# A change to a kernel

A Trainium2 kernel in Tile for eight cores. Each change is traced through the code before it is run; then its result is given, and at the end why.

## The inputs

From the reference program:

~~~python
kernel_name = 'mk_adj_preln_d1_adj_1024_567e30'
_drawn_inputs = setup_float32
def setup_float32(seed: int = 0):
    np.random.seed(seed)
    _w = jnp.asarray
    def _rec_inputs():
        import jax
        import jax.numpy as jnp
        _gk = jax.random.key(0)
        x = -0.0003929 + 0.9999 * jax.random.normal(jax.random.fold_in(_gk, 1), (32, 512, 1024), jnp.float32)
        _a = jax.random.bernoulli(jax.random.fold_in(_gk, 2), 0.0625, (512, 512))
        _a = jnp.logical_or(_a, jnp.swapaxes(_a, -1, -2))
        _a = jnp.logical_or(_a, jnp.eye(512, dtype=bool))
        _af = _a.astype(jnp.float32)
        _af = _af * jax.random.uniform(jax.random.fold_in(_gk, 3), (512, 512), jnp.float32, 0.05, 0.198159)
        adj = _af
        return x, adj
    x, adj = _rec_inputs()
    def _L0_gnn_setup():
        import jax, jax.numpy as jnp
        import numpy as np
        NEG_SLOPE = 0.01
        key = jax.random.key(0)
        k1, k2, k3, k4, k5 = jax.random.split(key, 5)
        B, C, N, O = (32, 512, 1024, 512)
        x = jax.random.normal(k1, (B, C, N), dtype=jnp.float32)
        wq = jax.random.normal(k2, (C,), dtype=jnp.float32) * (1.0 / np.sqrt(C))
        wk = jax.random.normal(k3, (C,), dtype=jnp.float32) * (1.0 / np.sqrt(C))
        wm = jax.random.normal(k4, (O, C), dtype=jnp.float32) * (1.0 / np.sqrt(C))
        bm = jax.random.normal(k5, (O,), dtype=jnp.float32) * 0.01
        return {'x': x, 'wq': wq, 'wk': wk, 'wm': wm, 'bm': bm}
    _L0_gnn_all = _L0_gnn_setup()
    _L0_gnn_in = {k: v for k, v in _L0_gnn_all.items() if k in ('wq', 'wk', 'bm', )}
    del _L0_gnn_all
    return {
        "x": x,
        "adj": adj,
        "L0_gnn_wq": _L0_gnn_in["wq"],
        "L0_gnn_wk": _L0_gnn_in["wk"],
        "L0_gnn_bm": _L0_gnn_in["bm"],
    }
def setup_float32(seed=0):
    import zlib
    import numpy as np
    out = dict(_drawn_inputs(seed))
    spreads = {}
    factors = {'L0_gnn_wq': 8.0, 'L0_gnn_wk': 8.0, 'L0_gnn_bm': 8.0}
    for name, (base, spread) in spreads.items():
        noise = np.random.default_rng([zlib.crc32(name.encode()), seed]).standard_normal(out[name].shape)
        drawn = base * np.exp(spread * noise) if base else spread * noise
        out[name] = jnp.asarray(drawn.astype(out[name].dtype))
    for name, factor in factors.items():
        out[name] = (out[name] * factor).astype(out[name].dtype)
    return out
def setup_inputs():
    return {k: jnp.asarray(v).astype(jnp.bfloat16) for k, v in setup_float32(0).items()}
~~~

## The kernel

This version passes the check below.

~~~python
import concourse.bass as bass
from concourse import mybir, masks
from concourse.libnrt import (TRN2_NUM_CORES_PER_NODE as NODE, PhysicalAddress,
    get_dma_mask_from_physical, logical_to_physical_core_id)
BF = mybir.dt.bfloat16
F32 = mybir.dt.float32
ET = mybir.EngineType
ALU = mybir.AluOpType
ACT = mybir.ActivationFunctionType
AX = mybir.AxisListType
NB = 4
SLOTS = 3
def input_shard_spec():
    return {"x": (("core_a", "core_b", "hbm"), None, None)}
def route(arm, src, dst):
    base = arm.logical - arm.logical % 8
    node4 = arm.node_id_4 & 1
    ps = logical_to_physical_core_id(base + src, node4, trn_type="TRN2")
    pd = logical_to_physical_core_id(base + dst, node4, trn_type="TRN2")
    pa = PhysicalAddress.from_phys(pd)
    return pa.rid, pa.pnc, get_dma_mask_from_physical(ps, pd)
class Rot:
    def __init__(self, tiles):
        self.t, self.i = tiles, 0
    def __call__(self):
        r = self.t[self.i % len(self.t)]
        self.i += 1
        return r
def kernel(tc, ins, outs):
    nc = tc.nc
    x, adj, out = ins["x"], ins["adj"], outs[0]
    wq, wk, bm = ins["L0_gnn_wq"], ins["L0_gnn_wk"], ins["L0_gnn_bm"]
    V, S, T = nc.vector, nc.scalar, nc.tensor
    with tc.sbuf_pool(name="sbuf", bufs=1) as pool, tc.psum_pool(name="ps", bufs=1) as pp, tc.manual_schedule(engines={ET.PE, ET.DVE, ET.Activation, ET.SP}):
        def sb(name, shape, dt=BF):
            return pool.tile(shape, dt, name=name)
        xt = [sb(f"xt{b}", [128, 4, 1024]) for b in range(NB)]
        adjn = sb("adjn", [128, 4, 512])
        wrow = sb("wrow", [12, 128])
        land = [[sb(f"land{s}_{k}", [128, 1024]) for k in range(SLOTS)] for s in range(1, 8)]
        for j in range(4):
            nc.sync.dma_start(out=xt[0][:, j, :], in_=x[0].rearrange("(j p) n -> p j n", p=128)[:, j, :])
        S.preload_act_table_set("natural_log_exp_and_others")
        for i, w in enumerate((wq, wk, bm)):
            nc.sync.dma_start(out=wrow[4 * i:4 * i + 4, :], in_=w.rearrange("(j p) -> j p", p=128))
        nc.sync.dma_start(out=adjn[:], in_=adj.rearrange("(j p) c -> p j c", p=128))
        for b in range(1, NB):
            nc.sync.dma_start(out=xt[b][:], in_=x[b].rearrange("(j p) n -> p j n", p=128))
        warm = sb("warm", [128, 512])
        V.memset(warm[:], 0.0)
        ident = sb("ident", [128, 128], F32)
        identb = sb("identb", [128, 128])
        sel = sb("sel", [128, 4, 128])
        selt = sb("selt", [128, 4], F32)
        ones = sb("ones", [1, 128], F32)
        comb = sb("comb", [128, 128])
        epst = sb("epst", [128, 1], F32)
        masks.make_identity(nc, ident[:])
        nc.gpsimd.memset(ones[:], 1.0)
        nc.gpsimd.memset(comb[:], 1.0 / 32)
        nc.gpsimd.memset(epst[:], 1e-5)
        V.tensor_copy(out=identb[:], in_=ident[:])
        def consts():
            for jj in range(4):
                V.tensor_reduce(out=selt[:, jj:jj + 1], in_=ident[:, jj:jj + 109:36], axis=AX.X, op=ALU.add)
            V.tensor_copy(out=sel[:], in_=selt[:, :, None].broadcast_to([128, 4, 128]))
        P = [pp.tile([128, 512], F32, name=f"bank{i}") for i in range(8)]
        rot = Rot(P)
        adjT = sb("adjT", [128, 4, 512])
        wT = sb("wT", [128, 12], F32)
        def prep(j):
            p = P[4 + j]
            for oo in range(4):
                T.matmul(p[:, 128 * oo:128 * oo + 128], adjn[:, oo, 128 * j:128 * j + 128], identb[:], start=True, stop=True)
        def prep_sc(j, act):
            d = D[0]
            if act:
                S.activation(out=d["adjs"][:, j, :], in_=P[4 + j][:], func=ACT.Copy, scale=d["rs"][:, j:j + 1])
            else:
                V.tensor_scalar(out=d["adjs"][:, j, :], in0=P[4 + j][:], scalar1=d["rs"][:, j:j + 1], scalar2=None, op0=ALU.mult)
        def prep_ev(j, act):
            if act:
                S.activation(out=adjT[:, j, :], in_=P[4 + j][:], func=ACT.Copy)
            else:
                V.tensor_copy(out=adjT[:, j, :], in_=P[4 + j][:])
        def prep_w():
            T.matmul(P[3][:, 0:12], wrow[:], identb[0:12, 0:12], start=True, stop=True)
            V.tensor_copy(out=wT[:], in_=P[3][:, 0:12])
        D = []
        for par in range(2):
            D.append(dict(
                h=sb(f"h{par}", [128, 4, 1024]), adjs=sb(f"adjs{par}", [128, 4, 512]),
                ws=sb(f"ws{par}", [128, 4, 2]), GT=sb(f"GT{par}", [128, 8, 512]),
                E=sb(f"E{par}", [128, 8, 1024]), st=sb(f"st{par}", [128, 4, 2, 6], F32),
                mv=sb(f"mv{par}", [128, 4, 2], F32), rs=sb(f"rs{par}", [128, 4], F32),
                qk=sb(f"qk{par}", [128, 8, 2], F32), qm=sb(f"qm{par}", [128, 4], F32),
                nk=sb(f"nk{par}", [128, 8], F32), d=sb(f"d{par}", [128, 8], F32),
                t=sb(f"t{par}", [128, 16], F32), r=sb(f"r{par}", [128, 8], F32),
                cw=sb(f"cw{par}", [128, 8, 32]), cf=sb(f"cf{par}", [128, 8], F32),
                nm=sb(f"nm{par}", [128, 1], F32),
                uvx=sb(f"uvx{par}", [128, 4, 32]), uvT=sb(f"uvT{par}", [128, 128]),
                u=sb(f"u{par}", [128, 1024]), v=sb(f"v{par}", [128, 1024]),
            ))
            nc.gpsimd.memset(D[par]["uvx"][:], 0.0)
        zs = sb("zs", [128, 1024])
        rz = sb("rz", [128, 1024], F32)
        tmp = Rot([sb(f"tmp{i}", [128, 1024]) for i in range(3)])
        ru = Rot([sb(f"ru{i}", [128, 1024]) for i in range(4)])
        def stat(b, j):
            d, X = D[b % 2], xt[b]
            for k in range(2):
                V.bn_stats(out=d["st"][:, j, k, :], in_=X[:, j, 512 * k:512 * k + 512])
            V.bn_aggr(out=d["mv"][:, j, :], in_=d["st"][:, j, :, :])
        def statk(b, j):
            d, X = D[b % 2], xt[b]
            for k in range(2):
                V.bn_stats(out=d["st"][:, j, k, :], in_=X[:, j, 512 * k:512 * k + 512])
        def aggr(b, j):
            d = D[b % 2]
            V.bn_aggr(out=d["mv"][:, j, :], in_=d["st"][:, j, :, :])
        def stat_act(b, j):
            d, X, w = D[b % 2], xt[b], tmp()
            S.activation(out=w[:], in_=X[:, j, :], func=ACT.Identity, scale=1.0 / 1024, accum_out=d["mv"][:, j, 0:1])
            S.activation(out=d["nm"][:], in_=d["mv"][:, j, 0:1], func=ACT.Copy, scale=-1.0 / 32)
            S.activation(out=w[:], in_=X[:, j, :], func=ACT.Square, scale=1.0 / 32, bias=d["nm"][:, 0:1], accum_out=d["mv"][:, j, 1:2])
        def hprime(b, j):
            d, X = D[b % 2], xt[b]
            V.tensor_scalar(out=d["h"][:, j, :], in0=X[:, j, :], scalar1=d["mv"][:, j, 0:1], scalar2=0.0, op0=ALU.subtract, op1=ALU.max)
        def rstd(b):
            d = D[b % 2]
            S.activation(out=d["rs"][:], in_=d["mv"][:, :, 1], func=ACT.Ln, bias=epst[:, 0:1])
            S.activation(out=d["rs"][:], in_=d["rs"][:], func=ACT.Exp, scale=-0.5)
        def scale_w(b):
            d = D[b % 2]
            V.tensor_tensor(out=d["ws"][:], in0=wT[:, 0:8].rearrange("p (i j) -> p j i", i=2), in1=d["rs"][:, :, None].broadcast_to([128, 4, 2]), op=ALU.mult)
        def scale_adj(b):
            d = D[b % 2]
            for j in range(4):
                V.tensor_scalar(out=d["adjs"][:, j, :], in0=adjT[:, j, :], scalar1=d["rs"][:, j:j + 1], scalar2=None, op0=ALU.mult)
        def qk(b, p):
            d = D[b % 2]
            for nj in range(8):
                for j in range(4):
                    T.matmul(p[:, 2 * nj:2 * nj + 2], d["h"][:, j, 128 * nj:128 * nj + 128], d["ws"][:, j, :], start=(j == 0), stop=(j == 3))
            V.tensor_reduce(out=d["qm"][:, 0:1], in_=p[:, 0:16:2], axis=AX.X, op=ALU.max)
            V.tensor_copy(out=d["qk"][:], in_=p[:, 0:16].rearrange("p (n i) -> p n i", i=2))
            V.tensor_scalar(out=d["nk"][:], in0=d["qk"][:, :, 1], scalar1=-1.0, scalar2=None, op0=ALU.mult)
        def qmax(b, p):
            d = D[b % 2]
            T.matmul(p[:, 128:256], d["qm"][:, 0:1].broadcast_to([128, 128]), ident[:], start=True, stop=True)
        def uv(b, p):
            d = D[b % 2]
            V.tensor_reduce(out=d["qm"][:, 1:2], in_=p[:, 128:256], axis=AX.X, op=ALU.max)
            V.tensor_scalar(out=d["t"][:, 0:8], in0=d["qk"][:, :, 1], scalar1=d["qm"][:, 1:2], scalar2=0.0, op0=ALU.add, op1=ALU.min)
            V.tensor_scalar(out=d["t"][:, 8:16], in0=d["nk"][:], scalar1=d["qm"][:, 1:2], scalar2=0.0, op0=ALU.subtract, op1=ALU.min)
            S.activation(out=d["uvx"][:, :, 0:16], in_=d["t"][:, None, :].broadcast_to([128, 4, 16]), func=ACT.Exp, scale=0.99)
            V.tensor_scalar(out=d["d"][:], in0=d["qk"][:, :, 0], scalar1=d["qm"][:, 1:2], scalar2=None, op0=ALU.subtract)
            S.activation(out=d["r"][:], in_=d["d"][:], func=ACT.Exp, scale=0.99)
            S.activation(out=d["cw"][:], in_=d["d"][:, :, None].broadcast_to([128, 8, 32]), func=ACT.Exp, scale=0.01)
        def cfc(b):
            d = D[b % 2]
            V.tensor_copy(out=d["cf"][:], in_=d["cw"][:, :, 0])
        def uvT(b, p=None):
            d = D[b % 2]
            p = p or rot()
            T.matmul(p[:, 256:384], d["uvx"][:].rearrange("p g k -> p (g k)"), identb[:], start=True, stop=True)
            V.tensor_copy(out=d["uvT"][:], in_=p[:, 256:384])
            cfc(b)
        def bcast(b, ps=None):
            d = D[b % 2]
            ps = ps or [rot() for _ in range(4)]
            for jj in range(4):
                for g in range(4):
                    T.matmul(ps[g][:, 128 * jj:128 * jj + 128], sel[32 * g:32 * g + 32, jj, :], d["uvT"][32 * g:32 * g + 32, :], start=True, stop=True, tile_position=(32 * g, 0))
            for g in range(4):
                w = d["u" if g < 2 else "v"][:, 512 * (g % 2):512 * (g % 2) + 512]
                if g == 2 or (g == 3 and b == 0):
                    V.tensor_copy(out=w, in_=ps[g][:])
                else:
                    S.activation(out=w, in_=ps[g][:], func=ACT.Copy)
        RU = {}
        def eact(b, j):
            d = D[b % 2]
            RU[b, j] = w = ru()
            S.activation(out=w[:], in_=d["u"][:], func=ACT.Copy, scale=d["r"][:, j:j + 1])
        def E(b, j):
            d = D[b % 2]
            if j % 2:
                if (b, j) not in RU:
                    eact(b, j)
                V.tensor_tensor(out=d["E"][:, j, :], in0=RU[b, j][:], in1=d["v"][:], op=ALU.max)
            else:
                V.scalar_tensor_tensor(out=d["E"][:, j, :], in0=d["u"][:], scalar=d["r"][:, j:j + 1], in1=d["v"][:], op0=ALU.mult, op1=ALU.max)
        def Gm(b, nj, p):
            d = D[b % 2]
            for j in range(4):
                T.matmul(p[:], d["h"][:, j, 128 * nj:128 * nj + 128], d["adjs"][:, j, :], start=(j == 0), stop=(j == 3))
        def Ge(b, nj, p):
            d = D[b % 2]
            S.activation(out=d["GT"][:, nj, :], in_=p[:], func=ACT.Copy, scale=d["cf"][:, nj:nj + 1])
        def Go(b, o, ps):
            d = D[b % 2]
            for hf in range(2):
                p = ps[hf]
                for q in range(4):
                    nj = 4 * hf + q
                    for j in range(4):
                        T.matmul(p[:, 128 * q:128 * q + 128], d["h"][:, j, 128 * nj:128 * nj + 128], d["adjs"][:, j, 128 * o:128 * o + 128], start=(j == 0), stop=(j == 3))
                for q in range(4):
                    nj = 4 * hf + q
                    S.activation(out=d["GT"][:, nj, 128 * o:128 * o + 128], in_=p[:, 128 * q:128 * q + 128], func=ACT.Copy, scale=d["cf"][:, nj:nj + 1])
        def Z(b, ps=None):
            d = D[b % 2]
            ps = ps or [rot(), rot()]
            for j in range(8):
                g = j % 4
                for k in range(2):
                    T.matmul(ps[k][32 * g:32 * g + 32, :], d["cw"][:, j, :], d["E"][:, j, 512 * k:512 * k + 512], start=(j < 4), stop=(j >= 4), tile_position=(0, 32 * g))
            for k in range(2):
                S.activation(out=zs[:, 512 * k:512 * k + 512], in_=ps[k][:], func=ACT.Copy)
        def Zc(b, ps=None):
            ps = ps or [rot(), rot()]
            for k in range(2):
                T.matmul(ps[k][:], comb[:], zs[:, 512 * k:512 * k + 512], start=True, stop=True)
                S.activation(out=rz[:, 512 * k:512 * k + 512], in_=ps[k][:], func=ACT.Ln)
            S.activation(out=rz[:], in_=rz[:], func=ACT.Exp, scale=-1.0)
        def oc(b, o, ps, js, ks=(0, 1)):
            d = D[b % 2]
            for j in js:
                for k in ks:
                    T.matmul(ps[k][:], d["GT"][:, j, 128 * o:128 * o + 128], d["E"][:, j, 512 * k:512 * k + 512], start=(j == 0), stop=(j == 7))
        pend = {}
        def ocm(b, o, ps, ks=(0, 1)):
            if (b, o) not in pend:
                pend[b, o] = tmp()
            w = pend[b, o]
            for k in ks:
                cs = slice(512 * k, 512 * k + 512)
                V.tensor_tensor(out=w[:, cs], in0=ps[k][:], in1=rz[:, cs], op=ALU.mult)
        def ocr(b, o):
            w = pend[b, o]
            S.activation(out=w[:], in_=w[:], func=ACT.Relu, bias=wT[:, 8 + o:9 + o])
        def oca(b, o):
            V.tensor_tensor(out=xt[b][:, o, :], in0=pend[b, o][:], in1=xt[b][:, o, :], op=ALU.add)
        def och(b, o, ps, k):
            cs = slice(512 * k, 512 * k + 512)
            w = tmp()
            V.tensor_tensor(out=w[:, 0:512], in0=ps[k][:], in1=rz[:, cs], op=ALU.mult)
            S.activation(out=w[:, 0:512], in_=w[:, 0:512], func=ACT.Relu, bias=wT[:, 8 + o:9 + o])
            V.tensor_tensor(out=xt[b][:, o, cs], in0=w[:, 0:512], in1=xt[b][:, o, cs], op=ALU.add)
        def heat(n, p):
            for i in range(n):
                T.matmul(p[:], warm[:, 0:128], warm[:], start=True, stop=True)
        R = range
        heat(10, P[0])
        statk(0, 0)
        statk(0, 1)
        stat_act(0, 2)
        aggr(0, 0)
        statk(0, 3)
        aggr(0, 1)
        aggr(0, 3)
        prep_w()
        for j in R(4):
            prep(j)
        rstd(0)
        for j in R(4):
            hprime(0, j)
            if j == 1:
                scale_w(0)
        for j in R(4):
            prep_sc(j, j >= 2)
        heat(3, P[0])
        qk(0, P[3])
        consts()
        heat(2, P[0])
        qmax(0, P[3])
        for j in R(4):
            prep_ev(j, True)
        uv(0, P[3])
        Gm(0, 0, P[0])
        heat(2, P[1])
        uvT(0, P[3])
        Ge(0, 0, P[0])
        heat(2, P[1])
        bcast(0, P[4:8])
        Gm(0, 1, P[1])
        Gm(0, 2, P[2])
        Ge(0, 1, P[1])
        eact(0, 1)
        E(0, 0)
        Gm(0, 3, P[0])
        Gm(0, 4, P[1])
        Ge(0, 2, P[2])
        eact(0, 3)
        E(0, 1)
        E(0, 2)
        Ge(0, 3, P[0])
        Gm(0, 5, P[2])
        Ge(0, 4, P[1])
        eact(0, 5)
        E(0, 3)
        E(0, 4)
        def mm(b, o, ps, i):
            d = D[b % 2]
            j, k = i // 2, i % 2
            T.matmul(ps[k][:], d["GT"][:, j, 128 * o:128 * o + 128], d["E"][:, j, 512 * k:512 * k + 512], start=(j == 0), stop=(j == 7))
        CH = [22, 17, 12]
        p0, p1, zz, c2 = P[4:6], P[6:8], P[0:2], P[2:4]
        prev, ne = None, 0
        def stats(n, mid=None):
            if n == 1:
                stat_act(n, 3)
            statk(n, 0)
            statk(n, 1)
            aggr(n, 0)
            if mid:
                mid()
            statk(n, 2)
            hprime(n, 0)
            aggr(n, 1)
            if n > 1:
                statk(n, 3)
            aggr(n, 2)
            if n > 1:
                aggr(n, 3)
            hprime(n, 1)
            hprime(n, 2)
            hprime(n, 3)
        for b in R(NB - 1):
            n = b + 1
            if b > 0:
                gb = [p0[0], p0[1], c2[1], zz[0], zz[1], c2[0], p0[0], p0[1]]
                for j in R(8):
                    Gm(b, j, gb[j])
                    Ge(b, j, gb[j])
                    if j == 0:
                        ocm(b - 1, 3, prev)
                    if j == 3:
                        ocr(b - 1, 3)
                    if ne < 8:
                        E(b, ne)
                        ne += 1
                p0, zz, c2 = [c2[1], zz[0]], [zz[1], c2[0]], [p0[0], p0[1]]
                Z(b, zz)
                stats(n, lambda: oca(b - 1, 3))
            tiny, p2, p3 = zz[0], [zz[1], c2[0]], p1
            sels = [p0[0], p0[1], c2[1], zz[0]]
            c = CH[b]
            hooks = {}
            def at(i, f, *args):
                hooks.setdefault(i, []).append((f, args))
            if b == 0:
                def g6():
                    Gm(0, 6, P[0])
                    Ge(0, 5, P[2])
                    eact(0, 7)
                    E(0, 5)
                def g7():
                    Gm(0, 7, P[1])
                    Ge(0, 6, P[0])
                    Ge(0, 7, P[1])
                    E(0, 6)
                    E(0, 7)
                at(4, g6)
                at(8, g7)
                at(8, stats, n)
                at(14, Z, b, zz)
                at(19, rstd, n)
                at(19, scale_w, n)
                at(21, Zc, b, c2)
                m0_, m1_ = 32, 37
            else:
                if b == 2:
                    at(4, rstd, n)
                at(5, Zc, b, c2)
                if b == 1:
                    at(6, rstd, n)
                at(6, scale_w, n)
                m0_, m1_ = (16, 32) if b == 1 else (17, 32)
            at(m0_, ocm, b, 0, p0)
            at(m0_ + 3, ocr, b, 0)
            at(m0_ + 6, oca, b, 0)
            at(m1_, ocm, b, 1, p1)
            at(m1_ + 3, ocr, b, 1)
            at(m1_ + 6, oca, b, 1)
            at(48, ocm, b, 2, p2)
            at(51, ocr, b, 2)
            at(55, oca, b, 2)
            at(c, qk, n, tiny)
            at(c + 4, qmax, n, tiny)
            at(c + 4, uv, n, tiny)
            at(c + 10, uvT, n, tiny)
            at(c + 10, scale_adj, n)
            sl = max(c + 14, m0_ + 6)
            at(sl, bcast, n, sels)
            at(sl, eact, n, 1)
            at(sl + 6, eact, n, 3)
            at(sl + 10, eact, n, 5)
            t = sl + 3
            ne = 0
            while t < 62 and ne < 8:
                at(t, E, n, ne)
                t += (5 if ne % 2 == 0 else 2)
                ne += 1
            for i in R(64):
                for f, args in hooks.get(i, []):
                    f(*args)
                if b == 0 and i < 32:
                    mm(b, (i // 2) % 2, (p0, p1)[(i // 2) % 2], 2 * (i // 4) + i % 2)
                else:
                    mm(b, i // 16, (p0, p1, p2, p3)[i // 16], i % 16)
            prev = p3
        b = NB - 1
        f = [p0[0], p0[1], c2[1], zz[0], zz[1], c2[0]]
        Go(b, 0, f[0:2])
        ocm(b - 1, 3, prev)
        while ne < 8:
            E(b, ne)
            ne += 1
        ocr(b - 1, 3)
        oca(b - 1, 3)
        ps = [f[2:4], f[4:6], prev, f[2:4]]
        Z(b, f[4:6])
        oc(b, 0, ps[0], R(8), [0])
        Zc(b, prev)
        oc(b, 0, ps[0], R(8), [1])
        for o in R(1, 4):
            Go(b, o, f[0:2])
            och(b, o - 1, ps[o - 1], 0)
            och(b, o - 1, ps[o - 1], 1)
            oc(b, o, ps[o], R(8), [0])
            oc(b, o, ps[o], R(8), [1])
        och(b, 3, ps[3], 0)
        och(b, 3, ps[3], 1)
        order = [(b, o) for b in range(NB) for o in range(4)]
        so = [l[:] for ls in land for l in ls]
        pieces = []
        for i, (b, o) in enumerate(order):
            if i < 15:
                pieces.append((i, b, o, slice(0, 1024), 0))
            else:
                pieces.append((i, b, o, slice(0, 512), 0))
                pieces.append((i, b, o, slice(512, 1024), 1))
        NS = 7 * SLOTS
        with tc.collective(replica_groups=[list(range(8))], shared_outs=so, sems=8 * SLOTS + 7) as cc:
            def rsem(s, i, h):
                return cc.sems[NS + SLOTS + s - 1] if h else cc.sems[(s - 1) * SLOTS + i % SLOTS]
            credit = cc.sems[NS:NS + SLOTS]
            for arm in tc.SwitchCoreId([ET.Pool, ET.SP], n=NODE):
                me = arm.logical % 8
                if me == 0:
                    cc.wait_entry_barrier(synchronizes=[so[0]])
                    for i, b, o, cs, h in pieces:
                        nc.sync.dma_start(out=out[b, 128 * o:128 * o + 128, cs], in_=xt[b][:, o, cs])
                        for s in range(1, 8):
                            l = land[s - 1][i % SLOTS]
                            n = bin(route(arm, s, 0)[2]).count("1")
                            cc.wait_inc(rsem(s, i, h), n, acquire=[l[:, cs]])
                            nc.sync.dma_start(out=out[s * 4 + b, 128 * o:128 * o + 128, cs], in_=l[:, cs])
                            if i + SLOTS < 16:
                                rid, pnc, mask = route(arm, 0, s)
                                mask = mask & -mask
                                cc.remote_sem_update(credit[i % SLOTS], pid=pnc, routing_id=rid, dma_engine_mask=mask, release=[l[:]])
                else:
                    rid, pnc, mask = route(arm, me, 0)
                    for i, b, o, cs, h in pieces:
                        l = land[me - 1][i % SLOTS]
                        if i >= SLOTS and not h:
                            cc.wait_inc(credit[i % SLOTS], 1, acquire_for_writing=[l[:]], block_collective=True)
                        cc.remote_dma(l[:, cs], xt[b][:, o, cs], remote_sem=rsem(me, i, h), pid=pnc, routing_id=rid, dma_engine_mask=mask)
~~~

## The check

Each version is built for the chip and then run in the instruction-level simulator with its race detector on. The run must end, and the outputs must be finite and agree with the reference within bounds. A version can fail by a data race, a semaphore race, a deadlock, NaN or inf, wrong values, a read of memory that it has not written, or a refusal by the build. The simulator fills memory that was never written with NaN and refuses most reads of bytes that still belong to an earlier tile. Tile gives a tile its slot at its first write; tiles of one tag take their slots in the order in which the code first writes them, while other ready work may be reordered; a deadlock over slots is found when the kernel is built.

## Change 1, to the kernel above

~~~diff
--- before.py
+++ after.py
@@ -246,7 +246,7 @@
             cs = slice(512 * k, 512 * k + 512)
             w = tmp()
             V.tensor_tensor(out=w[:, 0:512], in0=ps[k][:], in1=rz[:, cs], op=ALU.mult)
-            S.activation(out=w[:, 0:512], in_=w[:, 0:512], func=ACT.Relu, bias=wT[:, 8 + o:9 + o])
+            V.tensor_scalar(out=w[:, 0:512], in0=w[:, 0:512], scalar1=wT[:, 8 + o:9 + o], scalar2=0.0, op0=ALU.add, op1=ALU.max)
             V.tensor_tensor(out=xt[b][:, o, cs], in0=w[:, 0:512], in1=xt[b][:, o, cs], op=ALU.add)
         def heat(n, p):
             for i in range(n):
@@ -422,30 +422,36 @@
         oca(b - 1, 3)
         ps = [f[2:4], f[4:6], prev, f[2:4]]
         Z(b, f[4:6])
-        oc(b, 0, ps[0], R(8), [0])
-        Zc(b, prev)
+        oc(b, 0, ps[0], R(5), [0])
+        for k in R(2):
+            ks = slice(512 * k, 512 * k + 512)
+            T.matmul(prev[k][:], comb[:], zs[:, ks], start=True, stop=True)
+            S.activation(out=rz[:, ks], in_=prev[k][:], func=ACT.Ln)
+            S.activation(out=rz[:, ks], in_=rz[:, ks], func=ACT.Exp, scale=-1.0)
+        oc(b, 0, ps[0], R(5, 8), [0])
+        och(b, 0, ps[0], 0)
         oc(b, 0, ps[0], R(8), [1])
+        och(b, 0, ps[0], 1)
         for o in R(1, 4):
             Go(b, o, f[0:2])
-            och(b, o - 1, ps[o - 1], 0)
-            och(b, o - 1, ps[o - 1], 1)
             oc(b, o, ps[o], R(8), [0])
+            och(b, o, ps[o], 0)
             oc(b, o, ps[o], R(8), [1])
-        och(b, 3, ps[3], 0)
-        och(b, 3, ps[3], 1)
+            och(b, o, ps[o], 1)
         order = [(b, o) for b in range(NB) for o in range(4)]
         so = [l[:] for ls in land for l in ls]
         pieces = []
+        HALF = [12, 15]
         for i, (b, o) in enumerate(order):
-            if i < 15:
+            if i not in HALF:
                 pieces.append((i, b, o, slice(0, 1024), 0))
             else:
                 pieces.append((i, b, o, slice(0, 512), 0))
                 pieces.append((i, b, o, slice(512, 1024), 1))
         NS = 7 * SLOTS
-        with tc.collective(replica_groups=[list(range(8))], shared_outs=so, sems=8 * SLOTS + 7) as cc:
+        with tc.collective(replica_groups=[list(range(8))], shared_outs=so, sems=8 * SLOTS + 7 * len(HALF)) as cc:
             def rsem(s, i, h):
-                return cc.sems[NS + SLOTS + s - 1] if h else cc.sems[(s - 1) * SLOTS + i % SLOTS]
+                return cc.sems[NS + SLOTS + 7 * HALF.index(i) + s - 1] if h else cc.sems[(s - 1) * SLOTS + i % SLOTS]
             credit = cc.sems[NS:NS + SLOTS]
             for arm in tc.SwitchCoreId([ET.Pool, ET.SP], n=NODE):
                 me = arm.logical % 8
@@ -458,7 +464,7 @@
                             n = bin(route(arm, s, 0)[2]).count("1")
                             cc.wait_inc(rsem(s, i, h), n, acquire=[l[:, cs]])
                             nc.sync.dma_start(out=out[s * 4 + b, 128 * o:128 * o + 128, cs], in_=l[:, cs])
-                            if i + SLOTS < 16:
+                            if i + SLOTS < 16 and cs.stop == 1024:
                                 rid, pnc, mask = route(arm, 0, s)
                                 mask = mask & -mask
                                 cc.remote_sem_update(credit[i % SLOTS], pid=pnc, routing_id=rid, dma_engine_mask=mask, release=[l[:]])
~~~

### Trace

1. The diff, hunk by hunk:
   - `och`: the ScalarE `Relu` with bias becomes a VectorE `tensor_scalar` (add, then max). It touches `w` from the `tmp` rotation and `wT[:, 8 + o]`.
   - Tail of batch 3: `oc(b, 0, ...)` for half 0 is split into `R(5)` and `R(5, 8)`. `Zc(b, prev)` is inlined between them with `Exp` per half of `rz`. The `och` calls move directly behind the `oc` of their half.
   - `HALF = [12, 15]`: piece 12 is also sent in two halves.
   - `sems` grows from 31 to 24 + 14 = 38, and `rsem` gets a new index.
   - The credit is sent only when `cs.stop == 1024`.

2. Is the new `tensor_scalar` legal, and does it compute the same function? Input and output are both `w[:, 0:512]`, bf16 in SBUF, partitions 0 to 127. `scalar1` is a [128, 1] F32 column and `scalar2` is the immediate 0.0. The Trainium skill's scalar operand section allows a pointer scalar at its own dtype and restricts only pairs of pointers, of which there is one here. The result is max(w + bm, 0), which is `Relu(w + bias)`. The operation is in place with exactly equal ranges, so the half-split of a 2-port mode reads each element through the same port that writes it. `wT[:, 8:12]` holds `bm`: `wrow` rows 8 to 11 are filled from `bm` and transposed in `prep_w`, long before. The value is right.

3. Three consecutive VectorE instructions now chain through `w`: the multiply, the add/max, and the add into `xt`. The engine's pipeline flush does not make a same-engine read-after-write safe, so a semaphore is needed. `w` is an ordinary tile and every operand is declared, so the framework's access tracking places those waits; `manual_schedule` fixes order and the kernel writes no waits of its own for compute. `oca` after `ocm` mixes engines through the same tracking. No hidden state is involved here.

4. Rotation of `tmp` (three tiles): could an `och` reuse a tile still owned by `pend[2, 3]`? `ocm(2,3)`, `ocr(2,3)` and `oca(2,3)` all stand before the first `och`. Eight `och` calls then cycle the three tiles, each fully consumed by its own third instruction before a later call overwrites it on the same engine. No live value is lost.

5. Banks at the tail. For b=0: p0=[4,5], p1=[6,7], zz=[0,1], c2=[2,3]. For b=1: p0=[3,0], zz=[1,2], c2=[4,5]. For b=2: p0=[5,1], zz=[2,4], c2=[3,0], and prev=[6,7]. So f=[5,1,0,2,4,3], and `ps` = [0,2], [4,3], [6,7], [0,2]. `Go` uses 5 and 1; `Z` uses 4 and 3.

6. Does splitting the accumulation of bank 0 break it? `oc(..., R(5), [0])` issues j=0..4 with `start` on j=0. Then come two `comb` matmuls with `start=True` into banks 6 and 7. The cleared region is one 2 KiB bank times the written quadrants, so bank 0's bits stay set. `R(5, 8)` issues j=5,6,7 with `start=False`, and j=7 stops. All eight terms are added once.

7. The inlined `Zc`. `zs` halves are written by `Z`'s two copies before the `comb` matmuls read them. Banks 6 and 7 were last read by `ocm(2, 3, prev)`, which precedes in the code, so the overwrite waits on it. `rz[:, ks]` gets `Ln`, then `Exp` with scale -1 over the same half; both halves of `rz` are produced before the first `och`. The old readers of `rz`, in `ocm(2,3)`, also precede. Values equal the old whole-width `Exp`.

8. Moved `och` calls. `och(b,0,ps[0],0)` reads bank 0 after j=7, and `oc(...,[1])` writes bank 2, a different bank. At o=1: `Go` in 5,1, `oc` into 4 then 3, whose `Z` copies came earlier. At o=3: `oc` into 0 and 2, whose readers `och(3,0,...)` stand earlier in program order. PE then waits on VectorE only for those older reads; VectorE waits on PE for earlier matmuls; ScalarE no longer takes part in `och`. Every dependency points backwards in code order, so no cycle forms.

9. Semaphore indices. NS=21, credits are 21 to 23. For h=1, i=12: 24 + s - 1 gives 24 to 30. For i=15: 31 + s - 1 gives 31 to 37. The size is 38, so the last index fits. `HALF.index(i)` is evaluated only when h is 1, so i is always 12 or 15. Sender with `me` and receiver with `s` compute the same index.

10. Credits by hand. For i=0 the slice stops at 1024 and credit 0 is sent; i=3 waits for it. For i=9, credit 0 is sent and i=12 h=0 waits with `acquire_for_writing=[l[:]]`; h=1 skips the wait, covered by the `block_collective=True` of that same wait, which holds the later sends. On core 0, i=12 h=0 stops at 512, so no credit; h=1 stops at 1024, 15 < 16, one credit. i=15 h=0 waits for exactly that one. For i=13, 14, 15 none is sent. Sends and waits per slot: slot 0 five and five (3, 6, 9, 12, 15), slots 1 and 2 four and four. Without the new condition, two credits would be sent for 12; the condition prevents that.

11. Could piece 15 overwrite slot 0 while the first half's store of 12 is still reading? Completion of two DMAs on one queue is not in general ordered. The update carries `release=[l[:]]`, the whole tile, which covers both stores' source ranges, so it waits for both.

12. Could one wait meet two increments? `rsem(s,12,0)` is reused by 15 h=0 only after the credit, which follows the wait for 12 h=0. The 12 h=1 and 15 h=1 signals have semaphores of their own. Blocking: the sender issues both halves of 12 without a credit wait between them, so core 0 receives both and then credits.

13. Stores of `xt[3][:, 0, cs]` for each half come after the `och` that writes that half. Ranges match.

14. No fault was found. The riskiest new access is the overwrite of landing slot 0 by piece 15 behind two separate stores of piece 12; `cs.stop == 1024` together with `release=[l[:]]` closes it. The residual doubt is how the collective's release handles two outstanding readers, which is not printed. The forecast is a pass.

Verdict before the run: it passes the check (chance of passing: 90 in 100).

### Result

The version passed the check.

## Why change 1 passed

A near version failed with a data race:

~~~text
concourse.bass_interp.WorkerRaceCondition: Worker process crashed during simulation: 1 (exit code 1)
Worker 1 raised bass_rust.RaceCondition: Multi-core race on land1_0_108: prior op issued by core 1, current op issued by core 1 (detected on core 0)
WRITE(land1_0_108) without proper synchronization with prior op WRITE(land1_0_108) that updates collective_24_88 to 16, but this WRITE only waited on collective_24_88 >= 0.
[cut]
~~~

From that version to this one:

~~~diff
--- before.py
+++ after.py
@@ -465,5 +465,5 @@
                             cc.wait_inc(rsem(s, i, h), n, acquire=[l[:, cs]])
                             nc.sync.dma_start(out=out[s * 4 + b, 128 * o:128 * o + 128, cs], in_=l[:, cs])
-                            if i + SLOTS < 16:
+                            if i + SLOTS < 16 and cs.stop == 1024:
                                 rid, pnc, mask = route(arm, 0, s)
                                 mask = mask & -mask
~~~

The easiest place to break is landing slot 0 on core 0, where piece 12 arrives as two halves but piece 15 waits for one credit: `if i >= SLOTS and not h:` with `cc.wait_inc(credit[i % SLOTS], 1, ...)`. The line that keeps it right is `if i + SLOTS < 16 and cs.stop == 1024:`. It sends one credit after the second half's store is in the code, so `release=[l[:]]` covers both stores, and the second store's read waits through `acquire=[l[:, cs]]` for that half to arrive.

The near version lacks only `cs.stop == 1024`. Piece 12's first half then sent a credit of its own, ordered behind the first half's arrival but not the second's. Core 1's wait has `block_collective=True`, so it holds its later sends, both halves of piece 15 included, but only until one credit arrives. The early credit met it, so core 1 could begin piece 15 while its own piece 12 second half was still landing. The message fits: two WRITEs on `land1_0_108`, both issued by core 1, the prior one raising `collective_24_88` to 16 and the current one having waited only for 0. The message does not name the pieces, but by `rsem` the writes to `land1_0` raise only indices 0, 24 and 31, and 24, `NS + SLOTS + 7 * 0 + 1 - 1`, is raised by piece 12's second half from core 1 alone; the only later write to the same columns is piece 15's second half. The deciding rule, one credit per whole-slot reuse, comes from the code; the message confirms it.

The trace in hindsight. The forecast was right. Step 10 decided it: it counted five credits and five waits on slot 0, four and four on slots 1 and 2, and noted that without the condition piece 12 would send two. The near version's race confirms that surplus. Steps 11 and 12 add the release over the whole tile and the separate semaphores.

Recounted: 24 + 14 = 38 semaphores, last index 37; the tail banks [5, 1, 0, 2, 4, 3] also hold.

Step 14's doubt about a release with two outstanding stores rested on code that is not printed; the pass settles it for the simulator, not for a chip. Step 3's reliance on placed semaphores between the three VectorE instructions is settled to the same extent.

To carry over. When one transfer into a reused landing slot is split into parts, count the credits sent against the credits awaited for that slot, and check that the single credit is ordered behind the reads of every part.
